# A change to a kernel

A Trainium2 kernel in raw Bass. Each change is traced through the code before it is run; then its result is given, and at the end why.

## The inputs

The reference program's inputs, by name, type and shape:

~~~text
x: float32 [16, 128, 512]
ctx_1024: float32 [16, 2048, 512]
L0_xattn_wq: float32 [512, 512]
L0_xattn_bq: float32 [512]
L0_xattn_wk: float32 [512, 512]
L0_xattn_bk: float32 [512]
L0_xattn_wv: float32 [512, 512]
L0_xattn_bv: float32 [512]
L0_xattn_wo: float32 [512, 512]
L0_xattn_bo: float32 [512]
L0_attn_in_proj_w: float32 [2048, 512]
L0_attn_conv_w: float32 [1024, 4]
L0_attn_conv_b: float32 [1024]
L0_attn_x_proj_w: float32 [64, 1024]
L0_attn_dt_proj_w: float32 [1024, 32]
L0_attn_dt_proj_b: float32 [1024]
L0_attn_A_log: float32 [1024, 16]
L0_attn_D: float32 [1024]
L0_attn_out_proj_w: float32 [512, 1024]
L0_attn_mlp_w1: float32 [2048, 512]
L0_attn_mlp_b1: float32 [2048]
L0_attn_mlp_w2: float32 [512, 2048]
L0_attn_mlp_b2: float32 [512]
L0_attn_norm1_w: float32 [512]
L0_ffn_cond: float32 [4, 2048, 256]
L0_ffn_mask: float32 [4, 2048]
L0_ffn_W_shared: float32 [512, 512]
L0_ffn_W_expert: float32 [512, 512]
L0_ffn_W_gate: float32 [512, 7]
L0_ffn_bias: float32 [512]
~~~

## The kernel

This version passes the check below. Parts that the changes do not touch are left out, as marked.

~~~python
from contextlib import ExitStack
import numpy as np
import concourse.bass as bass
from concourse import mybir
F32 = mybir.dt.float32
F32R = mybir.dt.float32r
ALU = mybir.AluOpType
ACT = mybir.ActivationFunctionType
AX = mybir.AxisListType
P = 128
LN_EPS = 1e-5
RMS_EPS = 1e-6
class Chain:
    def __init__(self, eng, sem):
        self.eng, self.sem, self.base, self.n = eng, sem, 0, 0
# ... lines 16 to 24 left out
def cross_attention(nc, x, wq_t, bq, ctx_t, wk_t, wv_t, bk, bv, bo, q_dram, attn_dram, x_dram, heads, semaphores):
# ... lines 26 to 47 left out
    with ExitStack() as ctx:
        def sb(name, shape, dt=F32):
            return ctx.enter_context(nc.sbuf_tensor(name, shape, dt))
        def sem(name):
            return semaphores.enter_context(nc.semaphore(name))
# ... lines 53 to 118 left out
        def block_cols(s):
            return slice(s * block_keys, (s + 1) * block_keys)
        def head_rows(j):
            return slice(j * hd, (j + 1) * hd)
# ... lines 123 to 186 left out
        def run_gpsimd(pool):
# ... lines 188 to 195 left out
            def low_part(n, slot):
                pool.wait_ge(c_hi_ready, n + 1)
                pool.tensor_tensor(c_lo[:, slot], c_raw[:], c_hi[:, slot].bitcast(F32),
                                   ALU.subtract).then_inc(c_lo_ready, 1)
# ... lines 200 to 222 left out
        def run_scalar(act):
            act.sem_inc(v_ready, chunks)
            def high_queries(i):
                for b in range(group):
                    act.wait_ge(turned, i * group + b + 1)
                    act.copy(xn_hi[i % 2][:, :, b * P:(b + 1) * P],
# ... lines 229 to 244 left out
            def batch(i):
                for s in range(blocks):
# ... lines 247 to 251 left out
                    for r in range(per_block):
# ... lines 253 to 257 left out
                        act.copy(v_sb[:, s * per_block + r, :], value_bank(s, r)).then_inc(v_ready, 1)
                for t in range(tiles):
# ... lines 260 to 266 left out
                    if t == 0:
                        act.wait_ge(proj_ready, (i + 1) * blocks * 2 * chunks)
                        act.copy(v_sb[:, tiles - 1, :], value_bank(blocks - 1, per_block - 1)).then_inc(v_ready, 1)
            with act.Fori(0, batches) as i:
                batch(i)
        def run_vector(dve):
# ... lines 273 to 277 left out
            def split_weights(n, loaded, hi, lo):
                dve.wait_ge(loaded, 16)
                raw = v_sb[:, n * chunks:(n + 1) * chunks, :]
                dve.tensor_copy(hi[:], raw).then_inc(weights_high, 1)
                dve.wait_ge(weights_high, n + 1)
                dve.tensor_tensor(lo[:], raw, hi[:].bitcast(F32), ALU.subtract).then_inc(weights_split, 1)
# ... lines 284 to 286 left out
            def normalise(i):
# ... lines 288 to 299 left out
                for b in range(group):
                    ins = dve.tensor_scalar(xn[:, b, :], x_sb[i][:, b, :], moments[:, b, 0:1],
                                            rstd[:, b:b + 1], ALU.subtract, ALU.mult)
                ins.then_inc(xn_ready, 1)
            def low_queries(i):
                for b in range(group):
                    cols = slice(b * P, (b + 1) * P)
                    dve.wait_ge(xn_hi_ready, i * group + b + 1)
                    dve.tensor_tensor(xn_lo[i % 2][:, :, cols], turned_ps[:, b, :].rearrange("p (k t) -> p k t", t=P),
                                      xn_hi[i % 2][:, :, cols].bitcast(F32), ALU.subtract).then_inc(xn_lo_ready, 1)
# ... lines 310 to 314 left out
            dve.tensor_tensor(wq_lo, wq, wq_hi.bitcast(F32), ALU.subtract).then_inc(wq_split, 1)
# ... lines 316 to 324 left out
            def split_queries(i):
# ... lines 326 to 328 left out
                dve.tensor_tensor(q_lo[:], q_raw[:], q_hi[:].bitcast(F32), ALU.subtract).then_inc(q_split, 1)
            def low_keys(n, s, g):
                dve.wait_ge(k_hi_ready, n * chunks + g + 1)
                dve.scalar_tensor_tensor(k_lo[:, g, block_cols(s)], proj[:, g % 2, :], bk_sb[:, g:g + 1],
                                         k_hi[:, g, block_cols(s)].bitcast(F32), ALU.add, ALU.subtract
# ... lines 334 to 341 left out
            def divide(i, g):
                n = i * chunks + g
                qs = slice(g * queries, (g + 1) * queries)
# ... lines 345 to 401 left out
        def run_tensor(pe):
# ... lines 403 to 413 left out
            def project_queries(i, g):
                if i * chunks + g >= 2:
                    pe.wait_ge(q_ready, i * chunks + g - 1)
                cols = slice(g * P, (g + 1) * P)
                for n, (w, a) in enumerate(((wq_hi, xn_hi), (wq_lo, xn_hi), (wq_hi, xn_lo))):
# ... lines 419 to 448 left out
            def project_k(i, s, g, first):
# ... lines 450 to 459 left out
                gs = slice(g * P, (g + 1) * P)
# ... lines 461 to 464 left out
            def project_v(i, s, r, part=None):
# ... lines 466 to 474 left out
                rs = slice(r * P, (r + 1) * P)
# ... lines 476 to 495 left out
            def score_tile(i, t):
                ts = slice(t * P, (t + 1) * P)
# ... lines 498 to 508 left out
                for g in range(chunks):
                    for n, (k_part, q_part) in enumerate(((k_hi, q_hi), (k_hi, q_lo), (k_lo, q_hi))):
# ... lines 511 to 582 left out
def mamba(nc, x, attn_dram, wo_t, w_in_t, conv_w, conv_b, w_x_t, w_dt_t, dt_b, a_log, d_skip,
# ... lines 584 to 586 left out
    taps = conv_w.shape[2]
    rank = w_dt_t.shape[0]
    states = a_log.shape[2]
    chunks, inner_chunks = width // P, inner // P
    group = 2
    steps = batches // group
    T = group * seq
    pairs = inner_chunks // 2
    SG = 2
    groups = states // SG
    units = groups * pairs
    rows = rank + 2 * states
    half = inner_chunks // 2
# ... lines 600 to 618 stand in the diff
        def sb(name, shape, dt=F32):
            return ctx.enter_context(nc.sbuf_tensor(name, shape, dt))
        def psum(name, shape):
            return ctx.enter_context(nc.psum_tensor(name, shape, F32))
        def sem(name):
            return semaphores.enter_context(nc.semaphore(name))
        xn = sb("b_xn", [P, 2, group, width])
        conv_w_sb, conv_b_sb = sb("b_conv_w", [P, inner_chunks, taps]), sb("b_conv_b", [P, inner_chunks])
        a_neg, d_sb = sb("b_a", [P, inner_chunks, states]), sb("b_d", [P, inner_chunks])
        ident = sb("b_ident", [P, P])
        zeros = sb("b_zeros", [P, SG * 2 * group])
        stats, moments = sb("b_stats", [P, group, 6]), sb("b_moments", [P, group, 2])
        eps_ln, eps_rms = sb("b_eps_ln", [P, group]), sb("b_eps_rms", [P, group])
# ... lines 632 to 668 left out
        x_product, tap_ready, x_taken = sem("b_x_product"), sem("b_tap_ready"), sem("b_x_taken")
# ... lines 670 to 697 left out
        def x_bank(n):
            return n % 3
        def z_bank(n):
            return 1 if n == 0 else 2
        def on_pool(i):
            return POOL_C_LAST if i == steps - 1 else POOL_C
        def wait_for_c_product(eng, i, m):
            if m in on_pool(i):
                eng.wait_ge(y_part_pool, i * len(POOL_C) + on_pool(i).index(m) + 1)
            else:
                made = [n for n in range(m + 1) if n not in on_pool(i)]
                eng.wait_ge(y_part, i * (units - len(POOL_C)) + len(made))
# ... lines 710 to 716 left out
        def run_sync(sp, store_last, wait_for_scores, load_first):
# ... lines 718 to 721 left out
            for half_k in range(2):
                wait_for_scores(half_k)
                ks = slice(half_k * chunks // 2, (half_k + 1) * chunks // 2)
                sp.dma_start(wo[:, ks], wo_v[:, ks]).then_inc(wo_loaded, 16)
# ... lines 726 to 760 left out
            def body(i, par, first, last):
# ... lines 762 to 773 left out
                else:
                    sp.wait_ge(dt_ready, i * 2 + 1)
                    sp.wait_ge(z_product, steps * pairs)
                    load_first(lambda unit: sp.wait_ge(scanned, i * units + unit + 1),
                               lambda unit: sp.wait_ge(summed, i * units + unit + 1 + 4))
# ... lines 779 to 796 left out
        def run_gpsimd(pool, in_last_step):
# ... lines 798 to 812 left out
            def norm_rstd(j):
# ... lines 814 to 818 left out
                pool.tensor_tensor(shift_ln[:], zeros[:, 0:group], shift_ln[:], ALU.subtract).then_inc(shift_ready, 1)
# ... lines 820 to 825 left out
            def rounding_error(j, h):
                pool.wait_ge(rounded, j * 2 + h + 1)
                pool.tensor_tensor(e_neg[h], e_neg[h], e_round[h], ALU.subtract).then_inc(low_ready, 1)
# ... lines 829 to 838 left out
            def make_dt_u(j, par, p):
                pool.wait_ge(dt_ready, j * 2 + p // 2 + 1)
                pool.wait_ge(u_ready, j + 1)
                pair = slice(2 * p, 2 * p + 2)
# ... lines 843 to 846 left out
            def body(i, par, first, last):
                j = i + 1
                for m in range(units):
# ... lines 850 to 861 left out
                    if m == POOL_DT_U1:
                        make_dt_u(i, par, 1)
                    if m == POOL_DT_H1:
                        make_dt(i, par, 1)
                    if m == POOL_DT_U2:
                        make_dt_u(i, par, 2)
                    if m == POOL_DT_U3:
                        make_dt_u(i, par, 3)
                    if not first and m == POOL_OUT:
                        weigh_out(i - 1)
                    if not last:
                        if m == POOL_RSTD:
                            norm_rstd(j)
                        if m in POOL_LOW:
                            rounding_error(j, POOL_LOW.index(m))
# ... lines 877 to 883 left out
        def run_scalar(act, in_last_step, attention_done):
# ... lines 885 to 904 left out
            def take_turned(j):
                for b in range(group):
                    act.wait_ge(turned, j * group + b + 1)
                    act.copy(xn_t[:, :, b * P:(b + 1) * P],
                             work[:, b, :].rearrange("p (k t) -> p k t", t=P)).then_inc(xn_t_ready, 1)
            def tap(j, par, n):
                act.wait_ge(x_product, j * pairs + n + 1)
                for cc in range(2):
                    c = 2 * n + cc
                    ins = act.activation(u[:, par, c, :], work[:, x_bank(n), cc * T:(cc + 1) * T], ACT.Identity,
                                         bias=conv_b_sb[:, c:c + 1], scale=conv_w_sb[:, c, taps - 1:taps])
                ins.then_inc(tap_ready, 1)
            def silu_u(j, par):
                for h in range(2):
                    act.wait_ge(x_taken, j * pairs + (h + 1) * (pairs // 2))
                    hc = slice(h * half, (h + 1) * half)
                    ins = act.activation(u[:, par, hc, :], u[:, par, hc, :], ACT.Silu)
                ins.then_inc(u_ready, 1)
            def take_z(j, par, n):
                act.wait_ge(z_product, j * pairs + n + 1)
                act.copy(gate[par][:, 2 * n:2 * n + 2, :],
# ... lines 926 to 929 left out
            def take_dbc(j, first):
# ... lines 931 to 933 left out
                act.copy(dt_low[0:rank, :], work[0:rank, 0, 0:T])
                act.copy(bc_rows[rank:rows, :], work[rank:rows, 0, 0:T]).then_inc(dbc_ready, 1)
# ... lines 936 to 955 left out
            def begin_sums(i, par, p):
                act.wait_ge(y_ready, i * pairs + p + 1)
                for cc in range(2):
                    c = 2 * p + cc
                    ins = act.activation(y_ps[:, cc * T:(cc + 1) * T], u[:, par, c, :], ACT.Copy, scale=d_sb[:, c:c + 1])
# ... lines 961 to 980 left out
            def body(i, par, first, last):
                j = i + 1
                for m in range(units):
# ... lines 984 to 997 left out
                    act.copy(slot[:, :, 0], zeros[:])
                    for s in range(SG):
                        for cc in range(2):
                            c, q = 2 * p + cc, (s * 2 + cc) * group
# ... lines 1002 to 1004 left out
                    if m == ACT_LOG1:
# ... lines 1006 to 1008 left out
                    if first:
                        if m in ACT_FIRST_Z:
                            take_z(i, par, 1 + ACT_FIRST_Z.index(m))
                    else:
                        if m == ACT_SQUARES:
                            take_squares(i - 1)
                        if m == ACT_SCALE:
# ... lines 1016 to 1019 left out
                    if m == ACT_XN:
                        layernorm(j, 1 - par)
                    if m == ACT_XN_T:
                        take_turned(j)
                    if m in ACT_TAP:
                        tap(j, 1 - par, ACT_TAP.index(m))
                    if m == ACT_U:
# ... lines 1027 to 1029 left out
                    if m in ACT_ABS:
                        take_t(j, 1 - par, ACT_ABS.index(m))
                    if m in ACT_EXP:
                        exp_of_abs(j, ACT_EXP.index(m))
                    if m in ACT_ROUND:
                        round_sum(j, ACT_ROUND.index(m))
                    if m == ACT_LOG0:
                        log(j, 0)
                    if m in ACT_Z:
                        take_z(j, 1 - par, ACT_Z.index(m))
# ... lines 1040 to 1042 left out
        def run_vector(dve, divide_last):
# ... lines 1044 to 1055 left out
            def convolve(j, par, n):
                dve.wait_ge(tap_ready, j * pairs + n + 1)
                for shift in range(1, taps):
                    for cc in range(2):
                        c = 2 * n + cc
                        out = by_batch(u[:, par, c, :])[:, :, shift:]
                        src = by_batch(work[:, x_bank(n), cc * T:(cc + 1) * T])[:, :, 0:seq - shift]
# ... lines 1063 to 1067 left out
            def rounding_error(j, h):
                dve.wait_ge(rounded, j * 2 + h + 1)
                dve.tensor_tensor(e_neg[h], e_neg[h], e_round[h], ALU.subtract).then_inc(low_ready, 1)
# ... lines 1071 to 1079 left out
            def end_pair(i, par, p):
                dve.wait_ge(summed, i * units + (p + 1) * groups + 4)
                dve.wait_ge(gate_ready, i + 1)
                pair = slice(2 * p, 2 * p + 2)
# ... lines 1084 to 1107 left out
            def body(i, par, first, last):
                j = i + 1
                chain.base, chain.n = (i + 1) * FRONT_LINKS, 0
                for m in range(units):
# ... lines 1112 to 1135 left out
                    if m in DVE_X1:
                        add_heads(j, DVE_X1.index(m), 2)
                    if m in DVE_CONV:
                        convolve(j, 1 - par, DVE_CONV.index(m))
# ... lines 1140 to 1143 left out
        def run_tensor(pe, values_last):
# ... lines 1145 to 1156 left out
                                    stop=(g == chunks - 1))
                ins.then_inc(o_ready, 1)
            def turn(j, par):
                pe.wait_ge(xn_ready, j + 1)
                if j >= 2:
                    pe.wait_ge(sum_ready, (j - 1) * group)
                for b in range(group):
                    for k in range(chunks):
                        ins = pe.transpose(work[:, b, k * P:(k + 1) * P], xn[:, par, b, k * P:(k + 1) * P], ident[:])
                    ins.then_inc(turned, 1)
            def project_in(bank, cc, col):
                for k in range(chunks):
# ... lines 1169 to 1182 stand in the diff
                        pe.wait_ge(x_taken, j * pairs + n + 2)
                    else:
                        pe.wait_ge(z_taken, j * pairs + n)
                ins = project_in(z_bank(n), cc, inner + (2 * n + cc) * P)
                if cc == 1:
                    ins.then_inc(z_product, 1)
            def project_x(j, par):
                pe.wait_ge(u_ready, j + 1)
                for c in range(inner_chunks):
                    ins = pe.matmul(work[0:rows, 0, 0:T], w_x[:, c], u[:, par, c, :],
                                    start=(c == 0), stop=(c == inner_chunks - 1))
                ins.then_inc(dbc_product, 1)
# ... lines 1195 to 1208 left out
                    pe.wait_ge(out_loaded, OUT_LOADED)
                    pe.wait_ge(t_taken, (i + (1 if last else 2)) * 2)
                for b in range(group):
                    for c in (2 * p, 2 * p + 1):
                        ins = pe.matmul(work[:, b, :], gate[par][:, c, b * P:(b + 1) * P], w_out[:, c, :],
                                        start=(c == 0), stop=(c == inner_chunks - 1))
                    if p == pairs - 1:
                        ins.then_inc(out_ready, 1)
            def front(j, par):
                for b in range(group):
                    project_heads(j, b, True)
                values_last()
# ... lines 1221 to 1227 stand in the diff
                pe.wait_ge(loaded, LOADED)
                project_x(j, par)
                for h in range(2):
                    project_dt(j, h)
                for n in range(1, pairs):
                    for cc in range(2):
                        project_in_z(j, n, cc)
            def body(i, par, first, last):
                j = i + 1
                for m in range(units):
                    p, g = m // groups, m % groups
                    if g == 0:
                        pe.wait_ge(y_begun, i * pairs + p + 1)
                    wait_for_c_product(pe, i, m)
                    for s in range(SG):
                        ins = pe.matmul(y_ps[:], ident[:], drive[:, m % 4, s].rearrange("p c t -> p (c t)"),
                                        start=False, stop=(g == groups - 1 and s == SG - 1), skip_group_check=True)
                    ins.then_inc(summed, 1)
                    if not first and m == PE_OUT_LAST:
                        project_out(i - 1, 1 - par, pairs - 1, False)
                    if not last:
                        if m in PE_HEADS:
# ... lines 1250 to 1257 stand in the diff
                            project_dt(j, PE_DT.index(m))
                        if m in PE_IN_Z:
                            project_in_z(j, PE_IN_Z.index(m) // 2, PE_IN_Z.index(m) % 2)
                    if m in PE_OUT:
                        project_out(i, par, PE_OUT.index(m), last)
            run_steps(pe, front, body, lambda: None)
            def sum_added(eng):
                eng.wait_ge(sum_ready, steps * group)
            return lambda: project_out(steps - 1, 1, pairs - 1, True), sum_added
        return run_sync, run_gpsimd, run_scalar, run_vector, run_tensor
def feed_forward(nc, x1_dram, zm_dram, w1_t, b1, w2_t, b2, norm_w, w_gate, w_shared_t, w_expert_t, bias, out, semaphores):
    batches, _, width = x1_dram.shape
    hidden = w2_t.shape[0]
    gates = w_gate.shape[1]
    chunks, hidden_chunks = width // P, hidden // P
    group = 2
    steps = batches // group
    T = group * P
    LOWEST = -3.4e38
    LAG = 3
    GATES_READY = 3
    piece = 2
    pieces = hidden_chunks // piece
# ... lines 1281 to 1286 stand in the diff
        def sb(name, shape, dt=F32):
            return ctx.enter_context(nc.sbuf_tensor(name, shape, dt))
        def psum(name, shape):
            return ctx.enter_context(nc.psum_tensor(name, shape, F32))
        def sem(name):
            return semaphores.enter_context(nc.semaphore(name))
        mix = sb("c_mix", [P, group, width])
        b2_sb, norm_sb, bias_sb = sb("c_b2", [P, width]), sb("c_norm", [P, width]), sb("c_bias", [P, width])
        w_g, w_g_parts = sb("c_w_g", [P, chunks, gates]), sb("c_w_g_parts", [P, chunks, 2, 8], F32R)
        mean_sq = sb("c_mean_sq", [P, group])
        rms_rstd, rstd = sb("c_rms_rstd", [P, group]), sb("c_rstd", [P, group])
        stats, moments = sb("c_stats", [P, group, 6]), sb("c_moments", [P, group, 2])
        top = sb("c_top", [P, group, 8])
# ... lines 1300 to 1303 left out
        with nc.sbuf_tensor("c_w1_raw", [P, chunks, hidden], F32) as w1_raw:
# ... lines 1305 to 1309 left out
        logits, b1_sb = sb("c_logits", [P, group, 8]), sb("c_b1", [P, hidden_chunks])
        zm = sb("c_zm", [P, 2, group, width])
        zm_hi, zm_lo = sb("c_zm_hi", [P, chunks, T], F32R), sb("c_zm_lo", [P, chunks, T], F32R)
        w2_hi = sb("c_w2_hi", [P, hidden_chunks, width], F32R)
        with nc.sbuf_tensor("c_w2_raw", [P, hidden_chunks, width], F32) as w2_raw:
            pass
        w2_lo = sb("c_w2_lo", [P, hidden_chunks, width], F32R)
        w_s_hi = sb("c_w_s_hi", [P, chunks, width], F32R)
        with nc.sbuf_tensor("c_w_s_raw", [P, chunks, width], F32) as w_s_raw:
            pass
        w_s_lo = sb("c_w_s_lo", [P, chunks, width], F32R)
        w_e_hi = sb("c_w_e_hi", [P, chunks, width], F32R)
        with nc.sbuf_tensor("c_w_e_raw", [P, chunks, width], F32) as w_e_raw:
            pass
        w_e_lo = sb("c_w_e_lo", [P, chunks, width], F32R)
        with nc.sbuf_tensor("c_squares", [P, width], F32) as squares_raw:
# ... lines 1326 to 1328 left out
        with nc.sbuf_tensor("c_h", [P, 4, T], F32) as h:
            pass
        h_lo = sb("c_h_lo", [P, 4, T], F32R)
        xf = sb("c_xf", [P, group, width])
        out_sb = x1 = xf
        squares = squares_raw[:]
        acc = psum("c_acc", [P, group, 512])
        experts_ps = psum("c_experts_ps", [P, 2, 512])
        turned_ps = psum("c_turned_ps", [P, group, 512])
        ring = psum("c_ring", [P, 2, 512])
        ready = sem("c_ready")
        zm_loaded, x1_loaded = sem("c_zm_loaded"), sem("c_x1_loaded")
        w1_loaded = (sem("c_w1_even_loaded"), sem("c_w1_odd_loaded"))
        w2_loaded = (sem("c_w2_even_loaded"), sem("c_w2_odd_loaded"))
# ... lines 1343 to 1348 stand in the diff
        h_used = sem("c_h_used")
        zm_biased = sem("c_zm_biased")
        mix_ready, squared, rms_ready = sem("c_mix_ready"), sem("c_squared"), sem("c_rms")
        x2_ready = sem("c_x2_ready")
        moments_ready, rstd_ready, xf_ready = sem("c_moments_ready"), sem("c_rstd_ready"), sem("c_xf_ready")
        xf_turned, xf_hi_ready, xf_lo_ready = sem("c_xf_turned"), sem("c_xf_hi_ready"), sem("c_xf_lo_ready")
        experts_high, experts_split = sem("c_experts_high"), sem("c_experts_split")
        gate_ready, gate_taken, w_g_split = sem("c_gate_ready"), sem("c_gate_taken"), sem("c_w_g_split")
        logits_ready, exp_ready = sem("c_logits_ready"), sem("c_exp_ready")
        ffn_ready, ffn_taken = sem("c_ffn_ready"), sem("c_ffn_taken")
        out_stored = sem("c_out_stored")
        dve_order = sem("c_dve_order")
        x1_v, zm_v, out_v = (t.rearrange("(s b) t d -> s t b d", b=group) for t in (x1_dram, zm_dram, out))
# ... lines 1362 to 1370 left out
        def piece_cols(n):
            return slice(n * piece * P, (n + 1) * piece * P)
        def piece_rows(n):
            return slice(n * piece, (n + 1) * piece)
        def load_w2(sp, n):
            sp.dma_start(w2_raw[:, piece_rows(n), :], w2_v[:, piece_rows(n), :]).then_inc(w2_loaded[n % 2], 16)
        def load_first(sp, wait_for_scan, wait_for_sum):
            for n in range(pieces):
# ... lines 1379 to 1387 left out
        def high_w1(act, m):
            if m in ACT_HIGH:
                n = ACT_HIGH.index(m)
                act.wait_ge(w1_loaded[n % 2], (n // 2 + 1) * 16)
                act.copy(w1_hi[:, :, piece_cols(n)], w1_raw[:, :, piece_cols(n)]).then_inc(w1_high, 1)
        def low_w1(pool, n):
            cols = piece_cols(n)
            pool.wait_ge(w1_high, n + 1)
            pool.tensor_tensor(w1_lo[:, :, cols], w1_raw[:, :, cols], w1_hi[:, :, cols].bitcast(F32),
                               ALU.subtract).then_inc(w1_split, 1)
        def first_low_w1(pool, m):
            if m in POOL_LOW:
                low_w1(pool, POOL_LOW.index(m))
        def run_sync(sp, store_last_zm):
# ... lines 1402 to 1404 left out
            for n in range(2, pieces):
# ... lines 1406 to 1411 left out
            sp.dma_start(w_s_raw[:], w_shared_t.rearrange("(k p) o -> p k o", p=P)).then_inc(experts_loaded, 16)
            sp.dma_start(x1[:], x1_v[0]).then_inc(x1_loaded, 16)
            for dst, src in ((w_g[:], w_gate.rearrange("(k p) o -> p k o", p=P)),
                             (w_e_raw[:], w_expert_t.rearrange("(k p) o -> p k o", p=P))):
                sp.dma_start(dst, src).then_inc(experts_loaded, 16)
# ... lines 1417 to 1430 left out
            sp.wait_ge(out_stored, 16 * (steps + group))
        CONSTS_LOADED, EXPERTS_LOADED = 3 * 16, 3 * 16
        def run_gpsimd(pool, weigh_last):
            pool.memset(ident[:], 0.0).then_inc(ready, 1)
            pool.memset(eps_ln[:], LN_EPS).then_inc(ready, 1)
            pool.memset(eps_rms[:], RMS_EPS).then_inc(ready, 1)
            pool.memset(minus_half[:], -0.5).then_inc(ready, 1)
            pool.memset(logits[:], LOWEST).then_inc(ready, 1)
            pool.wait_ge(ready, 5)
            pool.affine_select(out=ident[:], in_=ident[:], compare_op=ALU.not_equal, fill=1.0, base=0,
                               pattern=[[-1, P]], channel_multiplier=1).then_inc(ready, 1)
            for n in range(len(POOL_LOW), pieces):
# ... lines 1443 to 1449 stand in the diff
            low_w2(1)
# ... lines 1451 to 1456 stand in the diff
                        ks = slice(2 * n, 2 * n + 2)
                        pool.wait_ge(experts_high, 2 * e + n + 1)
                        pool.tensor_tensor(lo[:, ks, :], raw[:, ks, :], hi[:, ks, :].bitcast(F32),
                                           ALU.subtract).then_inc(experts_split, 1)
            def make_rstd(n, out, variance, eps, done, at=slice(0, group)):
                pool.tensor_tensor(out[:, at], variance, eps[:, at], ALU.add).then_inc(done, 1)
                pool.wait_ge(done, n * 2 + 1)
                pool.tensor_tensor(out[:, at], out[:, at], minus_half[:, at], ALU.pow).then_inc(done, 1)
            def tail(t):
                ones = [slice(b, b + 1) for b in range(group)]
                for b in range(group):
                    pool.wait_ge(squared, t * group + b + 1)
                    make_rstd(t + b, rms_rstd, mean_sq[:, ones[b]], eps_rms, rms_ready, ones[b])
                for b in range(group):
                    pool.wait_ge(moments_ready, t + b + 1)
                    make_rstd(t + b, rstd, moments[:, ones[b], 1], eps_ln, rstd_ready, ones[b])
            def body(t, par, first, last):
                pool.wait_ge(consts_loaded, CONSTS_LOADED)
                pool.wait_ge(zm_turned, (t + 1) * group)
# ... lines 1476 to 1482 stand in the diff
                pool.wait_ge(squared, (t + 1) * group)
                make_rstd(t, rms_rstd, mean_sq[:], eps_rms, rms_ready)
                pool.wait_ge(moments_ready, t + 1)
                make_rstd(t, rstd, moments[:, :, 1], eps_ln, rstd_ready)
            run_steps(pool, body)
        def run_scalar(act, take_last_squares, scale_last):
            act.sem_inc(h_ready, 2)
            def take_zm(i):
                for b in range(group):
                    act.wait_ge(zm_turned, i * group + b + 1)
                    act.copy(zm_hi[:, :, b * P:(b + 1) * P],
                             turned_ps[:, b, :].rearrange("p (k t) -> p k t", t=P)).then_inc(zm_hi_ready, 1)
            def take_squares(t):
                for b in range(group):
                    act.wait_ge(mix_ready, t * group + b + 1 + group)
                    act.activation(squares, mix[:, b, :], ACT.Square, scale=float(width) ** -0.5,
                                   accum_out=mean_sq[:, b:b + 1]).then_inc(squared, 1)
                    act.wait_ge(squared, t * group + b + 1)
            def take_xf(t):
                for b in range(group):
                    act.wait_ge(xf_turned, t * group + b + 1)
                    cols, turned = slice(b * P, (b + 1) * P), turned_ps[:, b, :].rearrange("p (k t) -> p k t", t=P)
                    act.copy(xf_hi[:, :, cols], turned).then_inc(xf_hi_ready, 1)
            def exponentials(t):
                act.wait_ge(logits_ready, t + 1)
                for b in range(group):
# ... lines 1509 to 1514 stand in the diff
            def body(i, par, first, last):
                for m in range(hidden_chunks):
                    act.wait_ge(h_product, i * hidden_chunks + m + 1)
                    act.wait_ge(h_used, i * hidden_chunks + m + 1)
# ... lines 1519 to 1526 stand in the diff
                    if m == ACT_XF:
                        take_xf(i - 1)
                    if m == ACT_EXP:
                        exponentials(i - 1)
                if not last:
                    take_zm(i + 1)
            def tail(t):
                take_squares(t)
                take_xf(t)
                for b in range(group):
                    act.wait_ge(logits_ready, t + b + 1)
                    act.activation(exps[:, b, :], top[:, b, :], ACT.Exp, bias=neg_top[:, b:b + 1],
                                   accum_out=exp_sum[:, b:b + 1]).then_inc(exp_ready, 1)
            run_steps(act, body)
            tail(steps - 1)
        def run_vector(dve, add_last_input):
            chain = Chain(dve, dve_order)
            dve.sem_inc(h_lo_ready, 4)
            dve.sem_inc(mix_ready, group)
            dve.sem_inc(ffn_taken, 1)
            dve.wait_ge(ready, 6)
            TAIL_LINKS = group + 11
# ... lines 1549 to 1566 stand in the diff
                    dve.wait_ge(zm_hi_ready, i * group + b + 1)
                    dve.tensor_tensor(zm_lo[:, :, cols], turned_ps[:, b, :].rearrange("p (k t) -> p k t", t=P),
                                      zm_hi[:, :, cols].bitcast(F32), ALU.subtract).then_inc(zm_lo_ready, 1)
            def split_h(i, m):
                n = i * hidden_chunks + m
                dve.wait_ge(h_ready, n + 1 + 2)
                dve.wait_ge(h_used, n + 1)
                dve.tensor_copy(h_hi[:, m % 4, :], h[:, m % 4, :]).then_inc(h_hi_ready, 1)
                dve.wait_ge(h_hi_ready, n + 1)
                dve.tensor_tensor(h_lo[:, m % 4, :], h[:, m % 4, :], h_hi[:, m % 4, :].bitcast(F32),
                                  ALU.subtract).then_inc(h_lo_ready, 1)
            def add_mlp(t, par):
                dve.wait_ge(h_used, (t + 1) * hidden_chunks + 4)
# ... lines 1580 to 1599 left out
            def make_xf(t):
                dve.wait_ge(rstd_ready, t * 2 + 2)
                dve.wait_ge(out_stored, t * 16 + 16)
                for b in range(group):
                    ins = dve.tensor_scalar(xf[:, b, :], mix[:, b, :], moments[:, b, 0:1], rstd[:, b:b + 1],
                                            ALU.subtract, ALU.mult)
# ... lines 1606 to 1609 left out
            def split_xf(t, b):
                cols = slice(b * P, (b + 1) * P)
                dve.wait_ge(xf_hi_ready, t * group + b + 1)
                dve.tensor_tensor(xf_lo[:, :, cols], turned_ps[:, b, :].rearrange("p (k t) -> p k t", t=P),
                                  xf_hi[:, :, cols].bitcast(F32), ALU.subtract).then_inc(xf_lo_ready, 1)
            def take_gate(t):
                dve.wait_ge(gate_ready, t + 1)
                parts = turned_ps[:, 0, 0:group * 16].rearrange("p (b n e) -> p b n e", n=2, e=8)
                chain(dve.tensor_copy(logits[:, :, 0:gates], parts[:, :, 0, 0:gates]))
                dve.tensor_tensor(logits[:, :, 0:gates], logits[:, :, 0:gates], parts[:, :, 1, 0:gates], ALU.add
# ... lines 1620 to 1627 left out
                dve.wait_ge(exp_ready, t + 1)
                chain(dve.reciprocal(exp_sum[:], exp_sum[:]))
                chain(dve.tensor_tensor(two[:], exps[:, :, 0:2], exp_sum[:].unsqueeze(2).to_broadcast([P, group, 2]),
                                        ALU.mult))
                chain(dve.tensor_reduce(two_sum[:], two[:], AX.X, ALU.add))
                chain(dve.reciprocal(two_sum[:], two_sum[:]))
                chain(dve.tensor_tensor(two[:], two[:], two_sum[:].unsqueeze(2).to_broadcast([P, group, 2]), ALU.mult))
                chain(dve.tensor_reduce(token_weight[:], two[:], AX.X, ALU.add))
            def finish(t, b):
                dve.wait_ge(ffn_ready, t * group + b + 1)
                chain(dve.scalar_tensor_tensor(out_sb[:, b, :], experts_ps[:, 1, :], token_weight[:, b:b + 1],
                                               mix[:, b, :], ALU.mult, ALU.add))
# ... lines 1640 to 1659 stand in the diff
                        dve.wait_ge(consts_loaded, CONSTS_LOADED)
                    if m == DVE_X2:
                        make_x2(i - 1)
                    if m == DVE_XF:
                        make_xf(i - 1)
                    if m == DVE_LOW:
                        for b in range(group):
                            split_xf(i - 1, b)
                    if m == DVE_GATE:
                        take_gate(i - 1)
                    if m == DVE_WEIGHTS:
                        weigh(i - 1)
                    if m in DVE_OUT:
                        finish(i - 1, DVE_OUT.index(m))
# ... lines 1674 to 1676 left out
            def tail(t, par):
                ones = [slice(b, b + 1) for b in range(group)]
                def add(b):
                    dve.wait_ge(h_used, (t + 1) * hidden_chunks + 4 - (2 if b == 0 else 0))
# ... lines 1681 to 1694 left out
                def normalise(b):
                    dve.wait_ge(rstd_ready, (t + b) * 2 + 2)
                    dve.wait_ge(out_stored, t * 16 + 16)
                    dve.tensor_scalar(xf[:, b, :], mix[:, b, :], moments[:, b, 0:1], rstd[:, b:b + 1],
                                      ALU.subtract, ALU.mult).then_inc(xf_ready, 1)
# ... lines 1700 to 1702 left out
                def choose(b):
                    dve.wait_ge(gate_ready, t + b + 1)
                    parts = turned_ps[:, b, 0:16].rearrange("p (n e) -> p n e", e=8)
                    chain(dve.tensor_copy(logits[:, b, 0:gates], parts[:, 0, 0:gates]))
                    dve.tensor_tensor(logits[:, b, 0:gates], logits[:, b, 0:gates], parts[:, 1, 0:gates], ALU.add
# ... lines 1708 to 1747 left out
        def run_tensor(pe, project_last_out, sum_added):
# ... lines 1749 to 1759 left out
            def first_product(i, m, first):
                if m == 0:
                    pe.wait_ge(zm_lo_ready, (i + 1) * group)
                if first and m % piece == 0:
                    pe.wait_ge(w1_split, m // piece + 1)
                pe.wait_ge(h_ready, i * hidden_chunks + m + 1)
                cols = slice(m * P, (m + 1) * P)
                for n, (w, z) in enumerate(((w1_hi, zm_hi), (w1_lo, zm_hi), (w1_hi, zm_lo))):
# ... lines 1768 to 1771 left out
            def second_product(i, m, first):
# ... lines 1773 to 1776 left out
                if first and m % piece == 0:
                    pe.wait_ge(w2_split, m // piece + 1)
                pe.wait_ge(h_lo_ready, i * hidden_chunks + m + 1 + 4)
                for b in range(group):
                    rows = slice(b * P, (b + 1) * P)
                    for n, (a, w) in enumerate(((h_hi, w2_hi), (h_lo, w2_hi), (h_hi, w2_lo))):
                        ins = pe.matmul(acc[:, b, :], a[:, m % 4, rows], w[:, m, :], start=(m == 0 and n == 0),
                                        stop=(m == hidden_chunks - 1 and n == 2))
# ... lines 1785 to 1791 left out
            def gate(t):
                pe.wait_ge(w_g_split, GATES_READY)
                pe.wait_ge(xf_lo_ready, (t + 1) * group)
                for b in range(group):
                    cols, at = slice(b * P, (b + 1) * P), b * 16
                    for k in range(chunks):
                        pe.matmul(turned_ps[:, 0, at:at + 16], xf_hi[:, k, cols],
                                  w_g_parts[:, k].rearrange("p n e -> p (n e)"), start=(k == 0), stop=False)
                    for k in range(chunks):
                        ins = pe.matmul(turned_ps[:, 0, at:at + 8], xf_lo[:, k, cols], w_g_parts[:, k, 0, :],
                                        start=False, stop=(k == chunks - 1))
                ins.then_inc(gate_ready, 1)
            def shared(t, b):
                pe.wait_ge(ffn_taken, t * group + b + 1)
                pe.wait_ge(experts_split, 4)
                cols = slice(b * P, (b + 1) * P)
                for n, (a, w) in enumerate(((xf_hi, w_s_hi), (xf_hi, w_s_lo), (xf_lo, w_s_hi))):
# ... lines 1809 to 1811 left out
            def expert(t, b):
                cols = slice(b * P, (b + 1) * P)
                for n, (a, w) in enumerate(((xf_hi, w_e_hi), (xf_hi, w_e_lo), (xf_lo, w_e_hi))):
# ... lines 1815 to 1820 left out
            def body(i, par, first, last):
                for m in range(hidden_chunks):
# ... lines 1823 to 1827 left out
                    if m == PE_TURN:
# ... lines 1829 to 1831 left out
                    if m in PE_SHARED:
                        shared(i - 1, PE_SHARED.index(m))
                    if m in PE_EXPERT:
                        expert(i - 1, PE_EXPERT.index(m))
# ... lines 1836 to 1838 left out
                for m in range(hidden_chunks - LAG, hidden_chunks):
                    second_product(i, m, first)
            def tail(t):
                def last_products(b):
                    for m in range(hidden_chunks - LAG, hidden_chunks):
                        pe.wait_ge(h_lo_ready, t * hidden_chunks + m + 1 + 4)
                        for n, (a, w) in enumerate(((h_hi, w2_hi), (h_lo, w2_hi), (h_hi, w2_lo))):
                            ins = pe.matmul(acc[:, b, :], a[:, m % 4, b * P:(b + 1) * P], w[:, m, :], start=False,
                                            stop=(m == hidden_chunks - 1 and n == 2))
# ... lines 1848 to 1853 left out
                def gate_one(b):
                    cols = slice(b * P, (b + 1) * P)
                    pe.wait_ge(xf_lo_ready, t * group + b + 1)
                    for k in range(chunks):
                        pe.matmul(turned_ps[:, b, 0:16], xf_hi[:, k, cols],
                                  w_g_parts[:, k].rearrange("p n e -> p (n e)"), start=(k == 0), stop=False)
                    for k in range(chunks):
                        ins = pe.matmul(turned_ps[:, b, 0:8], xf_lo[:, k, cols], w_g_parts[:, k, 0, :],
                                        start=False, stop=(k == chunks - 1))
                    ins.then_inc(gate_ready, 1)
                def products(out, b, steps_of, first, last):
                    for n, (a, w) in enumerate(steps_of):
# ... lines 1866 to 1869 left out
                def expert_high(b):
# ... lines 1871 to 1873 left out
                    products(tail_banks(b)[1], b, ((xf_hi, w_e_hi), (xf_hi, w_e_lo)), True, False)
                def experts_rest(b):
                    shared_ps, expert_ps = tail_banks(b)
                    products(expert_ps, b, ((xf_lo, w_e_hi),), False, True).then_inc(ffn_ready, 1)
                    products(shared_ps, b, ((xf_hi, w_s_hi), (xf_hi, w_s_lo), (xf_lo, w_s_hi)), True, True
# ... lines 1879 to 1968 left out
~~~

## The check

Each version is built for the chip and then run in the instruction-level simulator with its race detector on. The run must end, and the outputs must be finite and agree with the reference within bounds. A version can fail by a data race, a semaphore race, a deadlock, NaN or inf, wrong values, a read of memory that it has not written, or a refusal by the build. The simulator fills memory that was never written with NaN and refuses most reads of bytes that still belong to an earlier tile.

## Change 1, to the kernel above

~~~diff
--- before.py
+++ after.py
@@ -600,19 +600,20 @@
     LAST_PAIR_AT = units - groups
     assert seq == P and inner_chunks == 2 * chunks == 8 and rows == 64 and pairs == 4 and taps == 4
     assert steps % 2 == 0 and rank % 32 == 0
-    PE_HEADS, PE_OUT_LAST, PE_TURN, PE_IN_X, PE_X, PE_DT = (0, 2), 3, 6, (8, 9, 10, 12), 16, (18, 21)
+    PE_HEADS, PE_OUT_LAST, PE_TURN, PE_X, PE_DT = (0, 2), 3, 5, 16, (18, 21)
+    PE_IN_X = (5, 7, 8, 8, 9, 9, 12, 12)
     PE_IN_Z, PE_OUT = (13, 14, 15, 17, 22, 23, 25, 26), (27, 29, 31)
-    POOL_DT_U1, POOL_DT_H1, POOL_DT_U2, POOL_DT_U3, POOL_RSTD, POOL_OUT = 0, 3, 6, 8, 5, 11
+    POOL_DT_U1, POOL_DT_H1, POOL_DT_U2, POOL_DT_U3, POOL_RSTD, POOL_OUT = 0, 3, 6, 8, 7, 11
     POOL_LOW = (26, 31)
     POOL_DT_H0 = 30
-    ACT_LOG1, ACT_SQUARES, ACT_XN, ACT_XN_T, ACT_SCALE, ACT_TAP, ACT_U = 1, 8, 7, 9, 13, (11, 12, 14, 16), 17
+    ACT_LOG1, ACT_SQUARES, ACT_XN, ACT_XN_T, ACT_SCALE, ACT_TAP, ACT_U = 1, 8, 6, 7, 13, (11, 12, 14, 16), 17
     ACT_Z, ACT_DBC, ACT_ABS, ACT_EXP = (18, 20, 26, 29), 19, (22, 25), (23, 28)
     ACT_ROUND, ACT_LOG0, ACT_GATE = (24, 30), 27, 4
     ACT_FIRST_Z = (0, 1, 2)
     DVE_SUM, DVE_X1, DVE_CONV = 5, (2, 4), (11, 12, 13, 15)
     Y_BEGIN = (2, 10, 18, 26)
     LATE_GROUPS = 3
-    POOL_C, POOL_C_LAST = (10, 11, 12, 17, 19), (9, 12, 26, 28)
+    POOL_C, POOL_C_LAST = (10, 11, 12, 14, 17, 19), (9, 12, 26, 28)
     C_BEHIND = 2
     bc_dram = nc.dram_tensor("bc_scratch", (steps, 2 * states, T), F32).ap()
     with ExitStack() as ctx:
@@ -1169,14 +1170,14 @@
                     ins = pe.matmul(work[:, bank, cc * T:(cc + 1) * T], w_in[:, k, col:col + P],
                                     xn_t[:, k, :], start=(k == 0), stop=(k == chunks - 1))
                 return ins
-            def project_in_x(j, n):
-                if n == 0:
+            def project_in_x(j, n, cc):
+                if n == 0 and cc == 0:
                     pe.wait_ge(xn_t_ready, (j + 1) * group)
-                if n == 3:
+                if n == 3 and cc == 0:
                     pe.wait_ge(x_taken, j * pairs + 1)
-                for cc in range(2):
-                    ins = project_in(x_bank(n), cc, (2 * n + cc) * P)
-                ins.then_inc(x_product, 1)
+                ins = project_in(x_bank(n), cc, (2 * n + cc) * P)
+                if cc == 1:
+                    ins.then_inc(x_product, 1)
             def project_in_z(j, n, cc):
                 if cc == 0:
                     if n < 2:
@@ -1221,7 +1222,8 @@
                 turn(j, par)
                 pe.wait_ge(x_half_loaded, X_HALF_LOADED)
                 for n in range(pairs):
-                    project_in_x(j, n)
+                    for cc in range(2):
+                        project_in_x(j, n, cc)
                 pe.wait_ge(z_half_loaded, Z_HALF_LOADED)
                 for cc in range(2):
                     project_in_z(j, 0, cc)
@@ -1250,8 +1252,9 @@
                             project_heads(j, PE_HEADS.index(m), False)
                         if m == PE_TURN:
                             turn(j, 1 - par)
-                        if m in PE_IN_X:
-                            project_in_x(j, PE_IN_X.index(m))
+                        for n, unit in enumerate(PE_IN_X):
+                            if unit == m:
+                                project_in_x(j, n // 2, n % 2)
                         if m == PE_X:
                             project_x(j, 1 - par)
                         if m in PE_DT:
@@ -1281,6 +1284,7 @@
     assert gates == 7 and steps % 2 == 0
     PE_TURN, PE_GATE, PE_SHARED, PE_EXPERT = 6, 8, (9, 12), (11, 13)
     ACT_SQUARES, ACT_XF, ACT_EXP, ACT_SCALE = 1, 7, 10, 2
+    ACT_EXPERTS = (12, 13, 14, 15)
     ACT_HIGH, POOL_LOW, LATE = (8, 9, 10, 11, 12, 13, 14, 15), (14, 17, 20, 23), 25
     DVE_ADD, DVE_X2, DVE_XF, DVE_LOW, DVE_GATE, DVE_WEIGHTS, DVE_OUT = 0, 3, 5, 7, 9, 11, (11, 14)
     with ExitStack() as ctx:
@@ -1343,6 +1347,7 @@
         consts_loaded, experts_loaded = sem("c_consts_loaded"), sem("c_experts_loaded")
         b1_loaded, w1_high = sem("c_b1_loaded"), sem("c_w1_high")
         w1_split, w2_high, w2_split = sem("c_w1_split"), sem("c_w2_high"), sem("c_w2_split")
+        w2_high_late = sem("c_w2_high_late")
         zm_turned, zm_hi_ready, zm_lo_ready = sem("c_zm_turned"), sem("c_zm_hi_ready"), sem("c_zm_lo_ready")
         h_product, h_ready = sem("c_h_product"), sem("c_h_ready")
         h_hi_ready, h_lo_ready = sem("c_h_hi_ready"), sem("c_h_lo_ready")
@@ -1443,7 +1448,10 @@
                 low_w1(pool, n)
             def low_w2(n):
                 rows = piece_rows(n)
-                pool.wait_ge(w2_high, n + 1)
+                if n < 2:
+                    pool.wait_ge(w2_high, n + 1)
+                else:
+                    pool.wait_ge(w2_high_late, n - 1)
                 pool.tensor_tensor(w2_lo[:, rows, :], w2_raw[:, rows, :], w2_hi[:, rows, :].bitcast(F32),
                                    ALU.subtract).then_inc(w2_split, 1)
             low_w2(0)
@@ -1451,6 +1459,12 @@
             weigh_last()
             for n in range(2, pieces):
                 low_w2(n)
+            def clear_gate():
+                pool.memset(w_g_parts[:].bitcast(F32), 0.0).then_inc(w_g_split, 1)
+            def low_gate():
+                pool.wait_ge(w_g_split, 2)
+                pool.tensor_tensor(w_g_parts[:, :, 1, 0:gates], w_g[:], w_g_parts[:, :, 0, 0:gates].bitcast(F32),
+                                   ALU.subtract).then_inc(w_g_split, 1)
             def low_experts():
                 for e, (raw, hi, lo) in enumerate(((w_s_raw, w_s_hi, w_s_lo), (w_e_raw, w_e_hi, w_e_lo))):
                     for n in range(2):
@@ -1476,7 +1490,9 @@
                 pool.tensor_tensor(zm[:, par], zm[:, par], b2_sb[:].unsqueeze(1).to_broadcast([P, group, width]),
                                    ALU.add).then_inc(zm_biased, 1)
                 if first:
+                    clear_gate()
                     low_experts()
+                    low_gate()
                 if last:
                     tail(t)
                     return
@@ -1509,6 +1525,17 @@
                     ins = act.activation(exps[:, b, :], top[:, b, :], ACT.Exp, bias=neg_top[:, b:b + 1],
                                          accum_out=exp_sum[:, b:b + 1])
                 ins.then_inc(exp_ready, 1)
+            def high_w2(n):
+                act.wait_ge(w2_loaded[n % 2], (n // 2 + 1) * 16)
+                act.copy(w2_hi[:, piece_rows(n), :], w2_raw[:, piece_rows(n), :]).then_inc(w2_high_late, 1)
+            def high_expert(n):
+                act.wait_ge(experts_loaded, EXPERTS_LOADED)
+                raw, hi = ((w_s_raw, w_s_hi), (w_e_raw, w_e_hi))[n // 2]
+                ks = slice(n % 2 * 2, n % 2 * 2 + 2)
+                act.copy(hi[:, ks, :], raw[:, ks, :]).then_inc(experts_high, 1)
+            def high_gate():
+                act.wait_ge(w_g_split, 1)
+                act.copy(w_g_parts[:, :, 0, 0:gates], w_g[:]).then_inc(w_g_split, 1)
             take_zm(0)
             take_last_squares()
             act.wait_ge(b1_loaded, 16)
@@ -1519,8 +1546,14 @@
                     act.activation(h[:, m % 4, :], ring[:, m % 2, 0:T], ACT.Gelu,
                                    bias=b1_sb[:, m:m + 1]).then_inc(h_ready, 1)
                     if first:
+                        if m % piece == 0 and m // piece + 2 < pieces:
+                            high_w2(m // piece + 2)
                         if m == ACT_SCALE:
                             scale_last()
+                        if m in ACT_EXPERTS:
+                            high_expert(ACT_EXPERTS.index(m))
+                        if m == ACT_EXPERTS[-1]:
+                            high_gate()
                         continue
                     if m == ACT_SQUARES:
                         take_squares(i - 1)
@@ -1549,18 +1582,6 @@
             def high_w2(n):
                 dve.wait_ge(w2_loaded[n % 2], (n // 2 + 1) * 16)
                 dve.tensor_copy(w2_hi[:, piece_rows(n), :], w2_raw[:, piece_rows(n), :]).then_inc(w2_high, 1)
-            def high_experts():
-                dve.wait_ge(experts_loaded, EXPERTS_LOADED)
-                for raw, hi in ((w_s_raw, w_s_hi), (w_e_raw, w_e_hi)):
-                    for n in range(2):
-                        dve.tensor_copy(hi[:, 2 * n:2 * n + 2, :], raw[:, 2 * n:2 * n + 2, :]).then_inc(experts_high, 1)
-            def split_gate():
-                dve.memset(w_g_parts[:].bitcast(F32), 0.0).then_inc(w_g_split, 1)
-                dve.wait_ge(w_g_split, 1)
-                dve.tensor_copy(w_g_parts[:, :, 0, 0:gates], w_g[:]).then_inc(w_g_split, 1)
-                dve.wait_ge(w_g_split, 2)
-                dve.tensor_tensor(w_g_parts[:, :, 1, 0:gates], w_g[:], w_g_parts[:, :, 0, 0:gates].bitcast(F32),
-                                  ALU.subtract).then_inc(w_g_split, 1)
             def split_zm(i):
                 for b in range(group):
                     cols = slice(b * P, (b + 1) * P)
@@ -1640,20 +1661,15 @@
                 dve.tensor_tensor(out_sb[:, b, :], out_sb[:, b, :], experts_ps[:, 0, :], ALU.add
                                   ).then_inc(ffn_taken, 1)
             split_zm(0)
+            high_w2(0)
             add_last_input()
-            for n in range(2):
-                high_w2(n)
+            high_w2(1)
             def body(i, par, first, last):
                 if not first:
                     chain.base, chain.n = (i - 1) * TAIL_LINKS, 0
                 for m in range(hidden_chunks):
                     split_h(i, m)
                     if first:
-                        if m % piece == 0 and m // piece + 2 < pieces:
-                            high_w2(m // piece + 2)
-                        if m == hidden_chunks - 1:
-                            high_experts()
-                            split_gate()
                         continue
                     if m == DVE_ADD:
                         add_mlp(i - 1, 1 - par)
~~~

### Trace

1. Hunks in order.
   - Mamba constants: PE_TURN 6→5. PE_IN_X becomes eight half entries, (5,7,8,8,9,9,12,12). POOL_RSTD 5→7, ACT_XN 7→6, ACT_XN_T 9→7. POOL_C gains 14.
   - `project_in_x` takes `cc`; `front` and `body` call it per half. It touches banks 0..2 of `work`, `xn_t`, `x_product`, `x_taken`.
   - Feed forward: ACT_EXPERTS and the semaphore `w2_high_late`.
   - Pool: `low_w2` waits on two names; `clear_gate` and `low_gate` are new (`w_g_parts`, `w_g_split`).
   - Scalar: `high_w2`, `high_expert`, `high_gate` are new.
   - Vector: the expert and gate helpers go. `high_w2(0)` moves before `add_last_input()`, and the calls in `body` go.

2. Do the half calls preserve the counts of `x_product`? Index 0 (unit 5) is n=0, cc=0; index 1 (unit 7) is n=0, cc=1 and increments. Units 8,8 give n=1; 9,9 give n=2; 12,12 give n=3. That is four increments a step, and `tap` waits for `j * pairs + n + 1`. In `front` both halves run for each n. The counts hold.

3. Bank 0 is written at unit 5 immediately after `turn`, which fills banks 0 and 1. Can this overwrite the transpose before ScalarE reads it? The cc=0 call waits `xn_t_ready >= (j + 1) * group`, and both copies in `take_turned` increment it on completion. Bank 0 is next written at unit 7, columns 256..511. Its `start` clears has_written bits of the whole bank, not data, as the Trainium skill's PSUM page says. The cc=0 group has already stopped, so nothing is lost.

4. Bank 1 is written at unit 8 and bank 2 at unit 9, one or two units earlier than before. The old z values are read by `take_z` at ScalarE units up to 29 of the preceding step, or at 0,1,2 of the first step. Those copies precede `take_turned` at unit 7 in a strict FIFO, and PE has waited on the latter. Bank 0 returns for n=3 at unit 12 behind `x_taken >= j*pairs+1`. The head product at PE unit 2 feeds the DVE addition that precedes `xn_ready`, so it is consumed too.

5. Does PE at unit 5 wait on something that waits on PE? `turn` needs `xn_ready`, from ScalarE unit 6, then the cc=0 call needs `xn_t_ready`, from ScalarE unit 7. ScalarE unit 6 needs the reciprocal root from Pool at unit 7. Before the Pool call stand `make_dt_u` for pairs 1 and 2 at units 0 and 6, which wait on `dt_ready` and `u_ready` of the present step; the second half's `dt_ready` is made by Pool's own `make_dt` at unit 3, from `log_ready` of ScalarE unit 1. No POOL_C entry is below 10. PE has already incremented `summed` for unit 5 before `turn`, so the ring `m % 4` lets units up to 9 be scanned. Pool lines 850 to 861 and the slot waits of ScalarE are left out. On the printed lines no cycle appears.

6. For j >= 2 `turn` also waits `sum_ready >= (j - 1) * group`, made at DVE unit 5 from `project_out` at PE unit 3. PE unit 3 is behind it, so this closes.

7. Convolution: ScalarE unit 11 takes product 0 (PE unit 7), DVE unit 11 convolves and frees bank 0, PE unit 12 writes n=3, ScalarE unit 16 taps it. The own wait of the n=3 write on PE at 12 needs nothing later than DVE unit 11, and the `drive` slot of DVE unit 11 is freed by unit 7. Closed.

8. POOL_C has six entries. Step i waits `i * 6 + index + 1` on `y_part_pool`; for unit 14 that is `6i + 4`. The last step starts at `(steps - 1) * 6` and uses the four entries of POOL_C_LAST. For DVE the base is `i * (32 - 6)`, computed from the length. At unit 14 `made` counts no pool entry. The producing lines are left out, but the printed waits scale consistently.

9. `w2_high`: DVE makes counts 1 and 2. ScalarE at m=0,2,4,6,8,10 makes pieces 2..7, so `w2_high_late` reaches 6. Pool waits 1,2 on the former, then `n - 1` = 1..6 on the latter. Each semaphore has one incrementing engine. `w2_lo` takes the space of `w2_raw`, and each pool subtract follows the high copy of the same piece.

10. Is there a loop through PE? `second_product` m=4 needs `w2_split` 3, from ScalarE m=0. Piece 7 serves m=14, 15 and is copied at m=10. ScalarE m=10 needs `h_used` 11; with the ring's initial four that is second product 6, piece 3, copied at m=2. ScalarE m=12 needs second product 8, piece 4, copied at m=4. No loop.

11. Does SP wait on `w2_high` for pieces past 1? A count above 2 would now never arrive. Lines 1402 to 1404 and 1406 to 1411 are left out; the printed lines show no such wait.

12. `w_g_split`: Pool memset gives 1, ScalarE waits 1 and gives 2, Pool waits 2 and gives 3, and `gate` waits GATES_READY = 3. ScalarE at m=15 waits for `clear_gate`, which Pool reaches after `low_w2(7)` (ScalarE m=10) and the zm bias. Pool then waits `experts_high` 1..4 from ScalarE m=12..15, in that order, and finally `low_gate`. No loop. All operands are in SBUF, so Pool may touch them.

13. Who loads `w_g` before Pool reads it? Three DMAs on `experts_loaded` give 48; ScalarE waits the full 48 before its first expert copy, and Pool's wait for 2 inherits that. `w_g_parts` is wholly zeroed before either partial write. The raw expert weights share space with the low parts, and `experts_high` orders each pair.

14. ScalarE waits for the expert loads at m=12, where DVE formerly waited at m=15. Could SP depend on later ScalarE work? The last scaling is ScalarE m=2, earlier. The expert loads themselves show no wait.

15. DVE `high_w2(0)` now stands before `add_last_input()`. It writes the first 4 KiB of `w2_hi` and waits `w2_loaded[0]` 16. Is that memory still used by mamba's tail, or that load issued after the last store? Both the layout and the load order are left out. The load's wait is kept, and no printed line places a live mamba tile there. ScalarE's later pieces come after `take_last_squares`, so they follow the last addition.

16. Forecast: no printed line shows a failure. The riskiest printed access is the bank 0 write at PE unit 5, closed by the `xn_t_ready` wait. The remaining doubt is the earlier `high_w2(0)` and any unprinted wait on `w2_high`.

Verdict before the run: it passes the check (chance of passing: 71 in 100).

### Result

The version passed the check.

## Why change 1 passed

A near version failed with a semaphore race:

~~~text
SemaphoreRace: Activation (I-4510) increments semaphore 223:c_w2_high from 2 to 3 and is not ordered after Pool (I-1679)'s wait for it >= 2, which can be met by DVE (I-7943) (incremented it to 2) and also by this update: on hardware the wait may pass after either.
~~~

From that version to this one:

~~~diff
--- before.py
+++ after.py
@@ -1348,4 +1348,5 @@
         b1_loaded, w1_high = sem("c_b1_loaded"), sem("c_w1_high")
         w1_split, w2_high, w2_split = sem("c_w1_split"), sem("c_w2_high"), sem("c_w2_split")
+        w2_high_late = sem("c_w2_high_late")
         zm_turned, zm_hi_ready, zm_lo_ready = sem("c_zm_turned"), sem("c_zm_hi_ready"), sem("c_zm_lo_ready")
         h_product, h_ready = sem("c_h_product"), sem("c_h_ready")
@@ -1448,5 +1449,8 @@
             def low_w2(n):
                 rows = piece_rows(n)
-                pool.wait_ge(w2_high, n + 1)
+                if n < 2:
+                    pool.wait_ge(w2_high, n + 1)
+                else:
+                    pool.wait_ge(w2_high_late, n - 1)
                 pool.tensor_tensor(w2_lo[:, rows, :], w2_raw[:, rows, :], w2_hi[:, rows, :].bitcast(F32),
                                    ALU.subtract).then_inc(w2_split, 1)
@@ -1524,5 +1528,5 @@
             def high_w2(n):
                 act.wait_ge(w2_loaded[n % 2], (n // 2 + 1) * 16)
-                act.copy(w2_hi[:, piece_rows(n), :], w2_raw[:, piece_rows(n), :]).then_inc(w2_high, 1)
+                act.copy(w2_hi[:, piece_rows(n), :], w2_raw[:, piece_rows(n), :]).then_inc(w2_high_late, 1)
             def high_expert(n):
                 act.wait_ge(experts_loaded, EXPERTS_LOADED)
~~~

The easiest place to break was the w2 hand-over. DVE keeps `high_w2(0)` and `high_w2(1)`, ScalarE takes pieces 2 to 7, and Pool waits for both. The near version counted all eight on `w2_high`. Its message says Activation's increment from 2 to 3 is not ordered after Pool's wait for `>= 2`, which DVE had met. The deciding rule is the message's: a wait must not be open to an increment that is ordered neither after it nor after the increments it counts. Pool's wait for 2 is `low_w2(1)`.

The fault is real by the code. Nothing printed orders ScalarE's piece 2 behind DVE's piece 1. Piece 2 waits for `w2_loaded[0] >= 32`, while `high_w2(1)` stands after `add_last_input()`. ScalarE could supply the second count, so Pool could read piece 1 of `w2_hi` for its subtract before it was written (not run).

Here `high_w2` on ScalarE increments `w2_high_late`. DVE brings `w2_high` to 1 and 2, and Pool waits for 1 and 2. ScalarE at m = 0, 2, 4, 6, 8, 10 brings the new semaphore to 1..6, and `pool.wait_ge(w2_high_late, n - 1)` asks for 1..6. Each has one producer in queue order.

`w_g_split` does have two producers, Pool and ScalarE, but `act.wait_ge(w_g_split, 1)` and `pool.wait_ge(w_g_split, 2)` chain them.

The trace in hindsight. The forecast was right, and step 9 decided it: counts 1, 2 and 1..6, with one incrementing engine on each w2 semaphore. It did not spell out that a shared count would race. Step 12 rightly closed the chained `w_g_split`.

Step 4 is false in "one or two units earlier": n=1 moved from unit 9 to 8 and n=2 from 10 to 9, one unit each. Its conclusion stands.

Steps 5, 8, 11 and 15 rested partly on left-out lines: slot waits, the producers of `y_part`, SP's waits and the layout. The pass settles for the simulator that there is no deadlock, no unmet wait on `w2_high` and no race from the earlier `high_w2(0)`. It settles nothing about the chip.

To carry over. When part of a loop of increments moves to another engine, check that each wait on the shared count cannot be met by the new engine's increment in place of the old one's; otherwise look for a separate semaphore, or waits that chain the producers, and recount both sides.
